# A change to a kernel

A Trainium2 kernel in Tile for eight cores. Each change is traced through the code before it is run; then its result is given, and at the end why.

## The kernel

This version passes the check below. Lines that stand in the diff are not repeated here, as marked.

~~~python
import numpy as np
import concourse.bass as bass
import concourse.tile as tile
from concourse import mybir
from concourse.masks import make_identity
ACT = mybir.ActivationFunctionType
OP = mybir.AluOpType
AX = mybir.AxisListType
F32 = mybir.dt.float32
BF = mybir.dt.bfloat16
P = 128
NG = 16
GS = 4
H = 8
D = 256
SHIFT = 39.6
ALL8 = ("core_a", "core_b", "hbm")
def input_shard_spec():
    return {
        "x": (ALL8, None, None),
        "adj": (ALL8, None, None),
        "L1_gnn_fc_w": (None, ALL8),
        "L1_gnn_fc_b": (ALL8,),
        "L1_gnn_fp_w": (ALL8, None),
    }
def kernel(tc, ins, outs):
# ... lines 27 to 33 stand in the diff
        tc.tile_pool(name="io", bufs=1) as io,
# ... lines 35 to 311 stand in the diff
~~~

## The check

Each version is built for the chip and then run in the instruction-level simulator with its race detector on. The run must end, and the outputs must be finite and agree with the reference within bounds. A version can fail by a data race, a semaphore race, a deadlock, NaN or inf, wrong values, a read of memory that it has not written, or a refusal by the build. The simulator fills memory that was never written with NaN and refuses most reads of bytes that still belong to an earlier tile. Tile gives a tile its slot at its first write; tiles of one tag take their slots in the order in which the code first writes them, while other ready work may be reordered; a deadlock over slots is found when the kernel is built.

## Change 1, to the kernel above

~~~diff
--- before.py
+++ after.py
@@ -27,7 +27,8 @@
     nc = tc.nc
     x, adj, out = ins["x"], ins["adj"], outs[0]
     groups = [list(range(8))]
-    MC = D + 2
+    MQ = D + 2
+    MC = D + 4
     PS = bass.MemoryType.PSUM
     with (
         tc.tile_pool(name="const", bufs=1) as cp,
@@ -35,277 +36,422 @@
         tc.tile_pool(name="work", bufs=2) as wk,
         tc.tile_pool(name="dram", bufs=2, space=bass.MemoryType.DRAM) as dp,
         tc.tile_pool(name="ps", bufs=1, space=PS) as ps,
+        tc.manual_schedule(),
     ):
+        NW = NG // GS
+        xv = x.rearrange("g n d -> n g d")
+        av = adj.rearrange("g n m -> n g m")
+        ov = out.rearrange("(r g) n d -> n r g d", r=8)
+        xs = [io.tile([P, GS, D], BF, name=f"x{G}") for G in range(NW)]
+        ads = [io.tile([P, GS, P], BF, name=f"a{G}") for G in range(NW)]
+        fcw = cp.tile([P, 2, D], BF, name="fcw")
+        fpx = cp.tile([P, 2, MQ], BF, name="fpx")
+        fcb = cp.tile([P, 2], BF, name="fcb")
+        w0 = cp.tile([P, 2, D], BF, name="w0")
+        b0 = cp.tile([P, D], BF, name="b0")
+        fpbc = cp.tile([P, 2], BF, name="fpbc")
+        qkb = cp.tile([P, 2], BF, name="qkb")
+        nc.sync.dma_start(out=fcw[:], in_=ins["L1_gnn_fc_w"].rearrange("(c p) d -> p c d", p=P))
+        nc.scalar.dma_start(out=fpx[:, :, D:D + 1], in_=ins["L1_gnn_q_w"].rearrange("(c p) d -> p c d", p=P))
+        nc.sync.dma_start(out=fpx[:, :, 0:D], in_=ins["L1_gnn_fp_w"].rearrange("(c p) d -> p c d", p=P))
+        nc.scalar.dma_start(out=fpx[:, :, D + 1:D + 2], in_=ins["L1_gnn_k_w"].rearrange("(c p) d -> p c d", p=P))
+        nc.sync.dma_start(out=xs[0][:], in_=xv[:, 0:GS, :])
+        nc.scalar.dma_start(out=fcb[:], in_=ins["L1_gnn_fc_b"].rearrange("(c p) -> p c", p=P))
+        nc.sync.dma_start(out=ads[0][:], in_=av[:, 0:GS, :])
+        nc.sync.dma_start(out=w0[:], in_=ins["L0_gnn_weight"].rearrange("(c p) d -> p c d", p=P))
+        nc.sync.dma_start(out=b0[:], in_=ins["L0_gnn_bias"][:].unsqueeze(0).to_broadcast([P, D]))
+        nc.sync.dma_start(out=xs[1][:], in_=xv[:, GS:2 * GS, :])
+        nc.sync.dma_start(out=ads[1][:], in_=av[:, GS:2 * GS, :])
+        nc.sync.dma_start(out=fpbc[:], in_=ins["L1_gnn_fp_b"].rearrange("(c p) -> p c", p=P))
+        nc.sync.dma_start(out=qkb[:, 0:1], in_=ins["L1_gnn_q_b"][:].unsqueeze(0).to_broadcast([P, 1]))
+        nc.sync.dma_start(out=qkb[:, 1:2], in_=ins["L1_gnn_k_b"][:].unsqueeze(0).to_broadcast([P, 1]))
+        def loads_late():
+            for G in range(2, NW):
+                nc.sync.dma_start(out=xs[G][:], in_=xv[:, G * GS:(G + 1) * GS, :])
+                nc.sync.dma_start(out=ads[G][:], in_=av[:, G * GS:(G + 1) * GS, :])
         ident = cp.tile([P, P], BF, name="ident")
         make_identity(nc, ident[:])
         maskg = cp.tile([P, GS, P], BF, name="maskg")
         maskh = cp.tile([P, H, P], BF, name="maskh")
         mg = cp.tile([P, GS], F32, name="mg")
         mh = cp.tile([P, H], F32, name="mh")
-        nc.vector.reduce_sum(out=mg[:], in_=ident[:, 0:GS * H].rearrange("p (g h) -> p g h", h=H), axis=AX.X)
-        nc.vector.reduce_sum(out=mh[:], in_=ident[:, 0:GS * H].rearrange("p (g h) -> p h g", h=H), axis=AX.X)
-        nc.vector.tensor_copy(maskg[:], mg[:].unsqueeze(2).to_broadcast([P, GS, P]))
-        nc.vector.tensor_copy(maskh[:], mh[:].unsqueeze(2).to_broadcast([P, H, P]))
-        xs, ads = [], []
-        xv = x.rearrange("g n d -> n g d")
-        av = adj.rearrange("g n m -> n g m")
-        for G in range(NG // GS):
-            xt = io.tile([P, GS, D], BF, name=f"x{G}")
-            at = io.tile([P, GS, P], BF, name=f"a{G}")
-            xs.append(xt)
-            ads.append(at)
-        fcw = cp.tile([P, 2, D], BF, name="fcw")
-        fpx = cp.tile([P, 2, MC], BF, name="fpx")
-        fcb = cp.tile([P, 2], BF, name="fcb")
-        w0 = cp.tile([P, 2, D], BF, name="w0")
-        b0 = cp.tile([P, D], BF, name="b0")
-        fpb = cp.tile([P, D], BF, name="fpb")
-        qkb = cp.tile([P, 2], BF, name="qkb")
-        nc.sync.dma_start(out=fcw[:], in_=ins["L1_gnn_fc_w"].rearrange("(c p) d -> p c d", p=P))
-        nc.sync.dma_start(out=xs[0][:], in_=xv[:, 0:GS, :])
-        nc.scalar.dma_start(out=fpx[:, :, 0:D], in_=ins["L1_gnn_fp_w"].rearrange("(c p) d -> p c d", p=P))
-        nc.scalar.dma_start(out=ads[0][:], in_=av[:, 0:GS, :])
-        nc.gpsimd.dma_start(out=fpx[:, :, D:D + 1], in_=ins["L1_gnn_q_w"].rearrange("(c p) d -> p c d", p=P))
-        nc.gpsimd.dma_start(out=fpx[:, :, D + 1:D + 2], in_=ins["L1_gnn_k_w"].rearrange("(c p) d -> p c d", p=P))
-        nc.gpsimd.dma_start(out=fcb[:], in_=ins["L1_gnn_fc_b"].rearrange("(c p) -> p c", p=P))
-        nc.scalar.dma_start(out=w0[:], in_=ins["L0_gnn_weight"].rearrange("(c p) d -> p c d", p=P))
-        nc.sync.dma_start(out=b0[:], in_=ins["L0_gnn_bias"][:].unsqueeze(0).to_broadcast([P, D]))
-        nc.sync.dma_start(out=fpb[:], in_=ins["L1_gnn_fp_b"][:].unsqueeze(0).to_broadcast([P, D]))
-        nc.gpsimd.dma_start(out=qkb[:, 0:1], in_=ins["L1_gnn_q_b"][:].unsqueeze(0).to_broadcast([P, 1]))
-        nc.gpsimd.dma_start(out=qkb[:, 1:2], in_=ins["L1_gnn_k_b"][:].unsqueeze(0).to_broadcast([P, 1]))
-        for G in range(1, NG // GS):
-            nc.sync.dma_start(out=xs[G][:], in_=xv[:, G * GS:(G + 1) * GS, :])
-            nc.sync.dma_start(out=ads[G][:], in_=av[:, G * GS:(G + 1) * GS, :])
-        nhalf = cp.tile([P, NG], F32, name="nhalf")
+        b0h = cp.tile([P, D], BF, name="b0h")
+        fks = [cp.tile([P, 2, P], BF, name=f"fk{i}") for i in range(2)]
+        rsns = [cp.tile([P, P], BF, name=f"rsn{i}") for i in range(2)]
+        nhalf = cp.tile([P, GS], F32, name="nhalf")
         nc.gpsimd.memset(nhalf[:], -0.5)
-        b0h = cp.tile([P, D], BF, name="b0h")
-        nc.vector.tensor_scalar(out=b0h[:], in0=b0[:], scalar1=0.5, scalar2=None, op0=OP.add)
+        for i in range(2):
+            nc.gpsimd.memset(fks[i][:], 0.0)
+            nc.gpsimd.memset(rsns[i][:], 0.0)
+        def consts():
+            nc.vector.reduce_sum(out=mg[:], in_=ident[:, 0:GS * H].rearrange("p (g h) -> p g h", h=H), axis=AX.X)
+            nc.vector.reduce_sum(out=mh[:], in_=ident[:, 0:GS * H].rearrange("p (g h) -> p h g", h=H), axis=AX.X)
+            nc.vector.tensor_copy(maskg[:], mg[:].unsqueeze(2).to_broadcast([P, GS, P]))
+            nc.vector.tensor_copy(maskh[:], mh[:].unsqueeze(2).to_broadcast([P, H, P]))
         fct = cp.tile([P, 2, D], BF, name="fct")
-        ptw = ps.tile([P, 2, D], BF, name="ptw", tag="tp")
-        for dc in range(2):
-            for ic in range(2):
-                nc.tensor.transpose(ptw[:, dc, ic * P:(ic + 1) * P], fcw[:, ic, dc * P:(dc + 1) * P], ident[:])
-        nc.vector.tensor_copy(fct[:], ptw[:])
         fcbb = cp.tile([P, 2, P], BF, name="fcbb")
-        nc.vector.tensor_copy(fcbb[:], fcb[:].unsqueeze(2).to_broadcast([P, 2, P]))
-        msg = cp.tile([P, 3, MC], BF, name="msg")
-        for s in range(3):
-            pm = ps.tile([P, MC], F32, name="pm", tag="v", bufs=2)
+        msg = cp.tile([P, 2, MC], BF, name="msg")
+        mall = cp.tile([P, 8, 2, MC], BF, name="mall")
+        cb = cp.tile([P, D], F32, name="cb")
+        bqk = cp.tile([P, H, 2], F32, name="bqk")
+        def fold():
+            ptw = ps.tile([P, 2, D], BF, name="ptw", tag="tp")
             for dc in range(2):
-                lt = fct[:, dc, s * P:(s + 1) * P] if s < 2 else fcbb[:, dc, :]
-                nc.tensor.matmul(pm[:], lt, fpx[:, dc, :], start=dc == 0, stop=dc == 1)
-            nc.scalar.activation(msg[:, s, :], pm[:], ACT.Copy)
-        mall = cp.tile([P, 8, 3, MC], BF, name="mall")
-        with tc.collective(replica_groups=groups, shared_outs=[mall[:]], sems=1) as cc:
-            (recv,) = cc.sems
-            inc = cc.remote_dma_broadcast_einops(
-                mall[:].rearrange("p r s c -> p r (s c)"), msg[:].rearrange("p s c -> p (s c)"),
-                remote_sem=recv, repeat="R p f -> S p R f")
-            cc.wait_inc(recv, inc, acquire=[mall[:]])
-        cb = cp.tile([P, D], F32, name="cb")
-        nc.vector.reduce_sum(out=cb[:], in_=mall[:, :, 2, 0:D].rearrange("p h o -> p o h"), axis=AX.X)
-        nc.vector.tensor_tensor(out=cb[:], in0=cb[:], in1=fpb[:], op=OP.add)
-        bqk = cp.tile([P, H, 2], F32, name="bqk")
-        nc.vector.tensor_tensor(
-            out=bqk[:], in0=mall[:, :, 2, D:MC], in1=qkb[:].unsqueeze(1).to_broadcast([P, H, 2]), op=OP.add)
-        st = {}
-        def l0(G):
+                for ic in range(2):
+                    nc.tensor.transpose(ptw[:, dc, ic * P:(ic + 1) * P], fcw[:, ic, dc * P:(dc + 1) * P], ident[:])
+            nc.scalar.activation(fct[:], ptw[:], ACT.Copy)
+            nc.scalar.activation(fcbb[:], fcb[:].unsqueeze(2).to_broadcast([P, 2, P]), ACT.Copy)
+            for s in range(2):
+                pm = ps.tile([P, MC], F32, name="pm", tag="v", bufs=2)
+                for dc in range(2):
+                    nc.tensor.matmul(
+                        pm[:, 0:MQ], fct[:, dc, s * P:(s + 1) * P], fpx[:, dc, :], start=dc == 0, stop=dc == 1)
+                for dc in range(2):
+                    nc.tensor.matmul(
+                        pm[:, MQ:MQ + 1], fpx[:, dc, s * P:(s + 1) * P], fcb[:, dc:dc + 1],
+                        start=dc == 0, stop=dc == 1)
+                for dc in range(2):
+                    nc.tensor.matmul(
+                        pm[:, MQ + 1:MC], fcbb[:, dc, :], fpx[:, dc, D + s:D + s + 1],
+                        start=dc == 0, stop=dc == 1)
+                nc.scalar.activation(msg[:, s, :], pm[:], ACT.Copy)
+            with tc.collective(replica_groups=groups, shared_outs=[mall[:]], sems=1) as cc:
+                (recv,) = cc.sems
+                inc = cc.remote_dma_broadcast_einops(
+                    mall[:].rearrange("p r s c -> p r (s c)"), msg[:].rearrange("p s c -> p (s c)"),
+                    remote_sem=recv, repeat="R p f -> S p R f")
+                cc.wait_inc(recv, inc, acquire=[mall[:]])
+        def bias_qk():
+            nc.vector.tensor_tensor(
+                out=bqk[:], in0=mall[:, :, :, MC - 1], in1=qkb[:].unsqueeze(1).to_broadcast([P, H, 2]), op=OP.add)
+        def bias_row():
+            cbc = cp.tile([P, 2], F32, name="cbc")
+            nc.vector.reduce_sum(out=cbc[:], in_=mall[:, :, :, MQ].rearrange("p h c -> p c h"), axis=AX.X)
+            nc.vector.tensor_tensor(out=cbc[:], in0=cbc[:], in1=fpbc[:], op=OP.add)
+            cbb = cp.tile([P, 2, P], BF, name="cbb")
+            nc.vector.tensor_copy(cbb[:], cbc[:].unsqueeze(2).to_broadcast([P, 2, P]))
+            pcb = ps.tile([P, D], F32, name="pcb", tag="sm")
+            for oc in range(2):
+                nc.tensor.matmul(pcb[:, oc * P:(oc + 1) * P], cbb[:, oc, :], ident[:], start=True, stop=True)
+            nc.vector.tensor_copy(cb[:], pcb[:])
+        st = [dict() for _ in range(NW)]
+        def a_stats(G):
+            s = st[G]
             xg, ag = xs[G], ads[G]
-            s = st[G] = {}
             bn = wk.tile([P, GS, 6], F32, name="bn1")
             mv = wk.tile([P, GS, 2], F32, name="mv1")
+            rs1 = s["rs1"] = wk.tile([P, GS], F32, name="rs1")
+            r1 = s["r1"] = wk.tile([P, GS, D], BF, name="r1")
+            amax = s["amax"] = wk.tile([P, GS], F32, name="amax", bufs=3)
             for g in range(GS):
                 nc.vector.bn_stats(bn[:, g, :], xg[:, g, :])
                 nc.vector.bn_aggr(mv[:, g, :], bn[:, g, :])
-            rs1 = wk.tile([P, GS], F32, name="rs1")
-            nc.gpsimd.tensor_scalar(out=rs1[:], in0=mv[:, :, 1], scalar1=1e-5, scalar2=None, op0=OP.add)
-            nc.gpsimd.tensor_tensor(out=rs1[:], in0=rs1[:], in1=nhalf[:, 0:GS], op=OP.pow)
-            r1 = wk.tile([P, GS, D], BF, name="r1")
-            for g in range(GS):
                 nc.vector.tensor_scalar(
                     out=r1[:, g, :], in0=xg[:, g, :], scalar1=mv[:, g, 0:1], scalar2=0.0,
                     op0=OP.subtract, op1=OP.max)
-            amax = wk.tile([P, GS], F32, name="amax", bufs=3)
+            nc.gpsimd.tensor_scalar(out=rs1[:], in0=mv[:, :, 1], scalar1=1e-5, scalar2=None, op0=OP.add)
+            nc.gpsimd.tensor_tensor(out=rs1[:], in0=rs1[:], in1=nhalf[:], op=OP.pow)
             nc.vector.reduce_max(out=amax[:], in_=ag[:], axis=AX.X)
-            dd = wk.tile([P, GS, P], F32, name="dd")
+        def a_prep(G):
+            s = st[G]
+            dd = wk.tile([P, GS, P], F32, name="dd", bufs=1)
             nc.gpsimd.tensor_tensor(
-                out=dd[:], in0=ag[:], in1=amax[:].unsqueeze(2).to_broadcast([P, GS, P]), op=OP.subtract)
-            ab = wk.tile([P, GS, P], BF, name="ab")
+                out=dd[:], in0=ads[G][:], in1=s["amax"][:].unsqueeze(2).to_broadcast([P, GS, P]), op=OP.subtract)
+            is1 = s["is1"] = wk.tile([P, GS], F32, name="is1", bufs=3)
+            gt1 = s["gt1"] = wk.tile([P, GS], F32, name="gt1", bufs=3)
+            nc.gpsimd.tensor_scalar(out=is1[:], in0=s["amax"][:], scalar1=1.0, scalar2=None, op0=OP.is_equal)
+            nc.gpsimd.tensor_scalar(
+                out=gt1[:], in0=s["amax"][:], scalar1=1.0, scalar2=float(np.exp(SHIFT)), op0=OP.is_gt, op1=OP.mult)
+            xb = s["xb"] = wk.tile([P, GS, D], BF, name="xb")
+            nc.gpsimd.tensor_tensor(
+                out=xb[:], in0=xs[G][:], in1=b0h[:].unsqueeze(1).to_broadcast([P, GS, D]), op=OP.add)
+            ab = s["ab"] = wk.tile([P, GS, P], BF, name="ab")
             nc.scalar.activation(ab[:], dd[:], ACT.Exp, scale=1e7)
-            pt = ps.tile([P, 2, GS, P], BF, name="pt", tag="tp")
-            for g in range(GS):
-                nc.tensor.transpose(pt[:, 0, g, :], ag[:, g, :], ident[:])
-            for g in range(GS):
-                nc.tensor.transpose(pt[:, 1, g, :], ab[:, g, :], ident[:])
-            adjt = wk.tile([P, GS, P], BF, name="adjt")
-            nc.vector.tensor_tensor(
-                out=adjt[:], in0=pt[:, 0], in1=rs1[:].unsqueeze(2).to_broadcast([P, GS, P]), op=OP.mult)
-            abt = wk.tile([P, GS, P], BF, name="abt", bufs=3)
-            nc.scalar.activation(abt[:], pt[:, 1], ACT.Copy)
-            is1 = wk.tile([P, GS], F32, name="is1", bufs=3)
-            gt1 = wk.tile([P, GS], F32, name="gt1", bufs=3)
-            nc.gpsimd.tensor_scalar(out=is1[:], in0=amax[:], scalar1=1.0, scalar2=None, op0=OP.is_equal)
-            nc.gpsimd.tensor_scalar(
-                out=gt1[:], in0=amax[:], scalar1=1.0, scalar2=float(np.exp(SHIFT)), op0=OP.is_gt, op1=OP.mult)
-            xb = wk.tile([P, GS, D], BF, name="xb")
+        def a_tr(G):
+            s = st[G]
+            pt = s["pt"] = ps.tile([P, 2, GS, P], BF, name="pt", tag="tp")
+            for g in range(GS):
+                nc.tensor.transpose(pt[:, 0, g, :], ads[G][:, g, :], ident[:])
+            for g in range(GS):
+                nc.tensor.transpose(pt[:, 1, g, :], s["ab"][:, g, :], ident[:])
+        def a_trev(G):
+            s = st[G]
+            adjt = s["adjt"] = wk.tile([P, GS, P], BF, name="adjt")
+            nc.vector.tensor_tensor(
+                out=adjt[:], in0=s["pt"][:, 0], in1=s["rs1"][:].unsqueeze(2).to_broadcast([P, GS, P]), op=OP.mult)
+            abt = s["abt"] = wk.tile([P, GS, P], BF, name="abt", bufs=3)
+            nc.scalar.activation(abt[:], s["pt"][:, 1], ACT.Copy)
+            s["x1"] = wk.tile([P, GS, D], BF, name="x1", bufs=3)
+            s["r2"] = wk.tile([P, GS, D], BF, name="r2")
+            s["bn2"] = wk.tile([P, GS, 6], F32, name="bn2")
+            s["mv2"] = wk.tile([P, GS, 2], F32, name="mv2")
+            s["rs2"] = wk.tile([P, GS], F32, name="rs2", bufs=3)
+            s["r2t"] = wk.tile([P, GS, 2, P], BF, name="r2t")
+            s["hb"] = wk.tile([P, GS, D], F32, name="hb", bufs=3)
+        def a_pa(G, pr):
+            s = st[G]
+            pa = s["pa", pr] = ps.tile([P, 2, 2, P], F32, name="pa", tag="l0", bufs=2)
+            for j in range(2):
+                for ic in range(2):
+                    nc.tensor.matmul(
+                        pa[:, j, ic, :], s["r1"][:, 2 * pr + j, ic * P:(ic + 1) * P], s["adjt"][:, 2 * pr + j, :],
+                        start=True, stop=True)
+        def a_aht(G, pr):
+            s = st[G]
+            aht = s["aht", pr] = wk.tile([P, 2, 2, P], BF, name="aht")
+            nc.scalar.activation(aht[:], s["pa", pr][:], ACT.Copy)
+        def a_po(G, pr):
+            s = st[G]
+            po = s["po", pr] = ps.tile([P, 2, D], F32, name="po", tag="l0", bufs=2)
+            for j in range(2):
+                for ic in range(2):
+                    nc.tensor.matmul(
+                        po[:, j, :], s["aht", pr][:, j, ic, :], w0[:, ic, :], start=ic == 0, stop=ic == 1)
+        def a_x1(G, pr):
+            s = st[G]
+            nc.vector.tensor_tensor(
+                out=s["x1"][:, 2 * pr:2 * pr + 2, :], in0=s["po", pr][:], in1=s["xb"][:, 2 * pr:2 * pr + 2, :],
+                op=OP.add)
+        def a_ln2(G, g):
+            s = st[G]
+            nc.vector.bn_stats(s["bn2"][:, g, :], s["x1"][:, g, :])
+            nc.vector.bn_aggr(s["mv2"][:, g, :], s["bn2"][:, g, :])
+            nc.vector.tensor_scalar(
+                out=s["r2"][:, g, :], in0=s["x1"][:, g, :], scalar1=s["mv2"][:, g, 0:1], scalar2=0.0,
+                op0=OP.subtract, op1=OP.max)
+        def a_rs2(G):
+            s = st[G]
+            nc.gpsimd.tensor_scalar(out=s["rs2"][:], in0=s["mv2"][:, :, 1], scalar1=1e-5, scalar2=None, op0=OP.add)
+            nc.gpsimd.tensor_tensor(out=s["rs2"][:], in0=s["rs2"][:], in1=nhalf[:], op=OP.pow)
+        def a_pr2(G, pr):
+            s = st[G]
+            pr2 = s["pr2", pr] = ps.tile([P, 2, 2, P], BF, name="pr2", tag="tp")
+            for j in range(2):
+                for ic in range(2):
+                    nc.tensor.transpose(pr2[:, j, ic, :], s["r2"][:, 2 * pr + j, ic * P:(ic + 1) * P], ident[:])
+        def a_r2t(G, pr):
+            s = st[G]
+            nc.scalar.activation(s["r2t"][:, 2 * pr:2 * pr + 2], s["pr2", pr][:], ACT.Copy)
+        def a_hb(G):
+            s = st[G]
+            for g in range(GS):
+                nc.gpsimd.tensor_scalar(
+                    out=s["hb"][:, g, :], in0=s["r2"][:, g, :], scalar1=s["rs2"][:, g:g + 1], scalar2=0.0,
+                    op0=OP.mult, op1=OP.add)
             nc.gpsimd.tensor_tensor(
-                out=xb[:], in0=xg[:], in1=b0h[:].unsqueeze(1).to_broadcast([P, GS, D]), op=OP.add)
-            x1 = wk.tile([P, GS, D], BF, name="x1", bufs=3)
-            bn2 = wk.tile([P, GS, 6], F32, name="bn2")
-            mv2 = wk.tile([P, GS, 2], F32, name="mv2")
-            r2 = wk.tile([P, GS, D], BF, name="r2", bufs=3)
-            for pr in range(GS // 2):
-                pa = ps.tile([P, 2, 2, P], F32, name="pa", tag="l0", bufs=2)
-                for j in range(2):
-                    for ic in range(2):
-                        nc.tensor.matmul(
-                            pa[:, j, ic, :], r1[:, 2 * pr + j, ic * P:(ic + 1) * P], adjt[:, 2 * pr + j, :],
-                            start=True, stop=True)
-                aht = wk.tile([P, 2, 2, P], BF, name="aht")
-                nc.scalar.activation(aht[:], pa[:], ACT.Copy)
-                po = ps.tile([P, 2, D], F32, name="po", tag="l0", bufs=2)
-                for j in range(2):
-                    for ic in range(2):
-                        nc.tensor.matmul(po[:, j, :], aht[:, j, ic, :], w0[:, ic, :], start=ic == 0, stop=ic == 1)
-                nc.vector.tensor_tensor(
-                    out=x1[:, 2 * pr:2 * pr + 2, :], in0=po[:], in1=xb[:, 2 * pr:2 * pr + 2, :], op=OP.add)
-            for g in range(GS):
-                nc.vector.bn_stats(bn2[:, g, :], x1[:, g, :])
-                nc.vector.bn_aggr(mv2[:, g, :], bn2[:, g, :])
-                nc.vector.tensor_scalar(
-                    out=r2[:, g, :], in0=x1[:, g, :], scalar1=mv2[:, g, 0:1], scalar2=0.0,
-                    op0=OP.subtract, op1=OP.max)
-            rs2 = wk.tile([P, GS], F32, name="rs2", bufs=3)
-            nc.gpsimd.tensor_scalar(out=rs2[:], in0=mv2[:, :, 1], scalar1=1e-5, scalar2=None, op0=OP.add)
-            nc.gpsimd.tensor_tensor(out=rs2[:], in0=rs2[:], in1=nhalf[:, 0:GS], op=OP.pow)
-            pr2 = ps.tile([P, GS, 2, P], BF, name="pr2", tag="tp")
+                out=s["hb"][:], in0=s["hb"][:], in1=cb[:].unsqueeze(1).to_broadcast([P, GS, D]), op=OP.add)
+        def b_pq(G):
+            s = st[G]
+            pq = s["pq"] = ps.tile([P, GS, H, 2], F32, name="pq", tag="sm")
             for g in range(GS):
                 for ic in range(2):
-                    nc.tensor.transpose(pr2[:, g, ic, :], r2[:, g, ic * P:(ic + 1) * P], ident[:])
-            r2t = wk.tile([P, GS, 2, P], BF, name="r2t", bufs=3)
-            nc.scalar.activation(r2t[:], pr2[:], ACT.Copy)
-            hb = wk.tile([P, GS, D], F32, name="hb", bufs=3)
-            for g in range(GS):
-                nc.gpsimd.tensor_scalar(
-                    out=hb[:, g, :], in0=r2[:, g, :], scalar1=rs2[:, g:g + 1], scalar2=0.0, op0=OP.mult, op1=OP.add)
-            nc.gpsimd.tensor_tensor(
-                out=hb[:], in0=hb[:], in1=cb[:].unsqueeze(1).to_broadcast([P, GS, D]), op=OP.add)
-            s.update(x1=x1, rs2=rs2, r2t=r2t, hb=hb, abt=abt, is1=is1, gt1=gt1)
-        def l1a(G):
-            s = st[G]
-            r2t, rs2 = s["r2t"], s["rs2"]
-            pq = ps.tile([P, GS, H, 2], F32, name="pq", tag="sm")
-            for g in range(GS):
-                for ic in range(2):
-                    nc.tensor.matmul(pq[:, g], r2t[:, g, ic, :], mall[:, :, ic, D:MC], start=ic == 0, stop=ic == 1)
-            kq = wk.tile([P, GS, H, 2], F32, name="kq")
-            nc.vector.tensor_tensor(
-                out=kq[:].rearrange("p g h t -> p g (h t)"), in0=pq[:].rearrange("p g h t -> p g (h t)"),
-                in1=rs2[:].unsqueeze(2).to_broadcast([P, GS, 2 * H]), op=OP.mult)
+                    nc.tensor.matmul(
+                        pq[:, g], s["r2t"][:, g, ic, :], mall[:, :, ic, D:MQ], start=ic == 0, stop=ic == 1)
+        def b_kq(G):
+            s = st[G]
+            kq = s["kq"] = wk.tile([P, GS, H, 2], F32, name="kq")
+            nc.vector.tensor_tensor(
+                out=kq[:].rearrange("p g h t -> p g (h t)"), in0=s["pq"][:].rearrange("p g h t -> p g (h t)"),
+                in1=s["rs2"][:].unsqueeze(2).to_broadcast([P, GS, 2 * H]), op=OP.mult)
             nc.vector.tensor_tensor(
                 out=kq[:].rearrange("p g h t -> p g (h t)"), in0=kq[:].rearrange("p g h t -> p g (h t)"),
                 in1=bqk[:].rearrange("p h t -> p (h t)").unsqueeze(1).to_broadcast([P, GS, 2 * H]), op=OP.add)
-            fk = wk.tile([P, 2, P], BF, name="fk")
-            nc.gpsimd.memset(fk[:], 0.0)
-            eq = wk.tile([P, GS, H], F32, name="eq")
+        def b_exp(G):
+            s = st[G]
+            fk, kq = fks[G % 2], s["kq"]
+            e01 = s["e01"] = wk.tile([P, GS, H], F32, name="e01")
+            eq = s["eq"] = wk.tile([P, GS, H], F32, name="eq")
+            nc.scalar.activation(e01[:], kq[:, :, :, 1], ACT.Exp, scale=0.01)
+            nc.scalar.activation(eq[:], kq[:, :, :, 0], ACT.Exp, scale=0.99)
             nc.scalar.activation(
                 fk[:, 0, 0:GS * H].rearrange("p (g h) -> p g h", h=H), kq[:, :, :, 1], ACT.Exp, scale=0.99)
-            nc.scalar.activation(eq[:], kq[:, :, :, 0], ACT.Exp, scale=0.99)
-            e01 = wk.tile([P, GS, H], F32, name="e01")
-            nc.scalar.activation(e01[:], kq[:, :, :, 1], ACT.Exp, scale=0.01)
+        def b_fk(G):
+            s = st[G]
+            fk, eq = fks[G % 2], s["eq"]
+            gsc = s["gsc"] = wk.tile([P, GS, H], F32, name="gsc")
+            nc.vector.tensor_tensor(
+                out=gsc[:], in0=s["e01"][:], in1=s["rs2"][:].unsqueeze(2).to_broadcast([P, GS, H]), op=OP.mult)
             nc.vector.tensor_tensor(
                 out=eq[:], in0=eq[:], in1=s["is1"][:].unsqueeze(2).to_broadcast([P, GS, H]), op=OP.mult)
             nc.vector.tensor_tensor(
                 out=fk[:, 1, 0:GS * H].rearrange("p (g h) -> p g h", h=H), in0=eq[:],
                 in1=s["gt1"][:].unsqueeze(2).to_broadcast([P, GS, H]), op=OP.add)
-            e01b = wk.tile([P, GS, H], BF, name="e01b")
-            nc.gpsimd.tensor_copy(e01b[:], e01[:])
-            gsc = wk.tile([P, GS, H], F32, name="gsc")
-            nc.vector.tensor_tensor(
-                out=gsc[:], in0=e01[:], in1=rs2[:].unsqueeze(2).to_broadcast([P, GS, H]), op=OP.mult)
-            pf = ps.tile([P, 2, P], BF, name="pf", tag="tp")
+            e01b = s["e01b"] = wk.tile([P, GS, H], BF, name="e01b")
+            nc.gpsimd.tensor_copy(e01b[:], s["e01"][:])
+        def b_pf(G):
+            s = st[G]
+            pf = s["pf"] = ps.tile([P, 2, P], BF, name="pf", tag="tp")
             for j in range(2):
-                nc.tensor.transpose(pf[:, j, :], fk[:, j, :], ident[:])
-            lk = wk.tile([P, GS, P], BF, name="lk")
-            nc.vector.tensor_tensor(
-                out=lk[:], in0=maskg[:], in1=pf[:, 0:1, :].to_broadcast([P, GS, P]), op=OP.mult)
-            rf = wk.tile([P, H, P], BF, name="rf")
-            nc.vector.tensor_tensor(
-                out=rf[:], in0=maskh[:], in1=pf[:, 1:2, :].to_broadcast([P, H, P]), op=OP.mult)
-            en = wk.tile([P, GS, H, P], BF, name="en")
-            psm = ps.tile([P, GS, H], F32, name="psm", tag="sm")
-            for g in range(GS):
-                for hh in range(2):
-                    py = ps.tile([P, 4, P], F32, name="py", tag="y", bufs=2)
-                    nc.tensor.matmul(py[:], lk[:, g, :], rf[:, 4 * hh:4 * hh + 4, :], start=True, stop=True)
-                    nc.vector.scalar_tensor_tensor(
-                        out=en[:, g, 4 * hh:4 * hh + 4, :], in0=py[:], scalar=1.0,
-                        in1=s["abt"][:, g:g + 1, :].to_broadcast([P, 4, P]), op0=OP.max, op1=OP.mult)
-                for h in range(H):
-                    nc.tensor.matmul(psm[:, g, h:h + 1], en[:, g, h, :], e01b[:, g, h:h + 1], start=True, stop=True)
-            rsn = wk.tile([P, P], BF, name="rsn")
-            nc.gpsimd.memset(rsn[:], 0.0)
+                nc.tensor.transpose(pf[:, j, :], fks[G % 2][:, j, :], ident[:])
+        def b_lr(G):
+            s = st[G]
+            lk = s["lk"] = wk.tile([P, GS, P], BF, name="lk")
+            nc.vector.tensor_tensor(
+                out=lk[:], in0=maskg[:], in1=s["pf"][:, 0:1, :].to_broadcast([P, GS, P]), op=OP.mult)
+            rf = s["rf"] = wk.tile([P, H, P], BF, name="rf")
+            nc.vector.tensor_tensor(
+                out=rf[:], in0=maskh[:], in1=s["pf"][:, 1:2, :].to_broadcast([P, H, P]), op=OP.mult)
+            s["en"] = wk.tile([P, GS, H, P], BF, name="en")
+            s["psm"] = ps.tile([P, GS, H], F32, name="psm", tag="sm")
+        def b_py(G, g, hh):
+            s = st[G]
+            py = s["py", g, hh] = ps.tile([P, 4, P], F32, name="py", tag="y", bufs=2)
+            nc.tensor.matmul(py[:], s["lk"][:, g, :], s["rf"][:, 4 * hh:4 * hh + 4, :], start=True, stop=True)
+        def b_en(G, g, hh):
+            s = st[G]
+            nc.vector.scalar_tensor_tensor(
+                out=s["en"][:, g, 4 * hh:4 * hh + 4, :], in0=s["py", g, hh][:], scalar=1.0,
+                in1=s["abt"][:, g:g + 1, :].to_broadcast([P, 4, P]), op0=OP.max, op1=OP.mult)
+        def b_sum(G, g):
+            s = st[G]
+            for h in range(H):
+                nc.tensor.matmul(
+                    s["psm"][:, g, h:h + 1], s["en"][:, g, h, :], s["e01b"][:, g, h:h + 1], start=True, stop=True)
+        def b_rs(G):
+            s = st[G]
+            rsn = rsns[G % 2]
             with nc.allow_low_precision(reason="softmax reciprocal feeds a bf16 matmul operand"):
-                nc.vector.reciprocal(rsn[:, 0:GS * H], psm[:].rearrange("p g h -> p (g h)"))
-            pn = ps.tile([P, P], BF, name="pn", tag="tp")
+                nc.vector.reciprocal(rsn[:, 0:GS * H], s["psm"][:].rearrange("p g h -> p (g h)"))
+            pn = ps.tile([P, P], BF, name="pn", tag="sm")
             nc.tensor.transpose(pn[:], rsn[:], ident[:])
             rst = wk.tile([GS * H, P], BF, name="rst")
             nc.vector.tensor_copy(rst[:], pn[0:GS * H, :])
             rd = dp.tile([GS * H, P], BF, name="rd")
             nc.sync.dma_start(out=rd[:], in_=rst[:])
-            rsb = wk.tile([P, GS, H * P], BF, name="rsb")
+            rsb = s["rsb"] = wk.tile([P, GS, H * P], BF, name="rsb", bufs=1)
             nc.sync.dma_start(
                 out=rsb[:].rearrange("p g f -> p (g f)"),
                 in_=rd[:].rearrange("a b -> (a b)").unsqueeze(0).to_broadcast([P, GS * H * P]))
-            for g in range(GS):
-                nc.vector.tensor_tensor(
-                    out=en[:, g].rearrange("p h n -> p (h n)"), in0=en[:, g].rearrange("p h n -> p (h n)"),
-                    in1=rsb[:, g], op=OP.mult)
-            s.update(en=en, gsc=gsc)
-        def l1b(G):
-            s = st[G]
-            r2t, gsc, en = s["r2t"], s["gsc"], s["en"]
-            for pr in range(GS // 2):
-                vs = []
-                for j in range(2):
-                    g = 2 * pr + j
-                    v = wk.tile([P, H, D], BF, name="v", bufs=6)
-                    for hp in range(H // 2):
-                        pv = ps.tile([P, 2, D], F32, name="pv", tag="v", bufs=2)
-                        for ic in range(2):
-                            nc.tensor.matmul(
-                                pv[:], r2t[:, g, ic, :], mall[:, 2 * hp:2 * hp + 2, ic, 0:D],
-                                start=ic == 0, stop=ic == 1)
-                        for k in range(2):
-                            h = 2 * hp + k
-                            nc.scalar.activation(v[:, h, :], pv[:, k, :], ACT.Copy, scale=gsc[:, g, h:h + 1])
-                    vs.append(v)
-                pav = ps.tile([P, 2, D], F32, name="pav", tag="l0", bufs=2)
-                for j in range(2):
-                    for h in range(H):
-                        nc.tensor.matmul(
-                            pav[:, j, :], en[:, 2 * pr + j, h, :], vs[j][:, h, :], start=h == 0, stop=h == H - 1)
-                t = wk.tile([P, 2, D], F32, name="t")
-                nc.vector.tensor_tensor(out=t[:], in0=pav[:], in1=s["hb"][:, 2 * pr:2 * pr + 2, :], op=OP.add)
-                th = t
-                nc.scalar.activation(th[:], t[:], ACT.Tanh, scale=0.5)
-                o = wk.tile([P, 2, D], BF, name="o", bufs=3)
-                nc.vector.scalar_tensor_tensor(
-                    out=o[:], in0=th[:], scalar=0.5, in1=s["x1"][:, 2 * pr:2 * pr + 2, :], op0=OP.mult, op1=OP.add)
-                idx = G * 2 + pr
-                ev = io.tile([P, 8, 2, D], BF, name="ev", bufs=4)
-                with tc.collective(replica_groups=groups, shared_outs=[ev[:]], sems=1) as cc:
-                    (recv,) = cc.sems
-                    inc = cc.remote_dma_broadcast_einops(
-                        ev[:].rearrange("p r g d -> p r (g d)"), o[:].rearrange("p g d -> p (g d)"),
-                        remote_sem=recv, repeat="R p f -> S p R f")
-                    cc.wait_inc(recv, inc, acquire=[ev[:]])
-                ov = out.rearrange("(r g) n d -> n r g d", r=8)
-                for j in range(2):
-                    nc.sync.dma_start(out=ov[:, :, 2 * idx + j, :], in_=ev[:, :, j, :])
-        l0(0)
-        for G in range(NG // GS):
-            l1a(G)
-            if G + 1 < NG // GS:
-                l0(G + 1)
-            l1b(G)
+        def b_norm(G, g):
+            s = st[G]
+            e = s["en"][:, g].rearrange("p h n -> p (h n)")
+            nc.vector.tensor_tensor(out=e, in0=e, in1=s["rsb"][:, g], op=OP.mult)
+        def v_mm(G, g, hp):
+            s = st[G]
+            if hp == 0:
+                s["v", g] = wk.tile([P, H, D], BF, name="v", bufs=8)
+            pv = s["pv", g, hp] = ps.tile([P, 2, D], F32, name="pv", tag="v", bufs=2)
+            for ic in range(2):
+                nc.tensor.matmul(
+                    pv[:], s["r2t"][:, g, ic, :], mall[:, 2 * hp:2 * hp + 2, ic, 0:D],
+                    start=ic == 0, stop=ic == 1)
+        def v_ev(G, g, hp):
+            s = st[G]
+            for k in range(2):
+                h = 2 * hp + k
+                nc.scalar.activation(
+                    s["v", g][:, h, :], s["pv", g, hp][:, k, :], ACT.Copy, scale=s["gsc"][:, g, h:h + 1])
+        def c_av(G, g):
+            s = st[G]
+            pr, j = divmod(g, 2)
+            if j == 0:
+                s["pav", pr] = ps.tile([P, 2, D], F32, name="pav", tag="l0", bufs=2)
+            for h in range(H):
+                nc.tensor.matmul(
+                    s["pav", pr][:, j, :], s["en"][:, g, h, :], s["v", g][:, h, :], start=h == 0, stop=h == H - 1)
+        def c_t(G, pr):
+            s = st[G]
+            t = s["t", pr] = wk.tile([P, 2, D], F32, name="t")
+            nc.vector.tensor_tensor(out=t[:], in0=s["pav", pr][:], in1=s["hb"][:, 2 * pr:2 * pr + 2, :], op=OP.add)
+        def c_tanh(G, pr):
+            t = st[G]["t", pr]
+            nc.scalar.activation(t[:], t[:], ACT.Tanh, scale=0.5)
+        def c_o(G, pr):
+            s = st[G]
+            o = s["o", pr] = wk.tile([P, 2, D], BF, name="o", bufs=3)
+            nc.vector.scalar_tensor_tensor(
+                out=o[:], in0=s["t", pr][:], scalar=0.5, in1=s["x1"][:, 2 * pr:2 * pr + 2, :],
+                op0=OP.mult, op1=OP.add)
+        def c_send(G, pr):
+            s = st[G]
+            ev = s["ev", pr] = io.tile([P, 8, 2, D], BF, name="ev", bufs=4)
+            with tc.collective(replica_groups=groups, shared_outs=[ev[:]], sems=1) as cc:
+                (recv,) = cc.sems
+                inc = cc.remote_dma_broadcast_einops(
+                    ev[:].rearrange("p r g d -> p r (g d)"), s["o", pr][:].rearrange("p g d -> p (g d)"),
+                    remote_sem=recv, repeat="R p f -> S p R f")
+                cc.wait_inc(recv, inc, acquire=[ev[:]])
+        def c_out(G, pr):
+            idx = G * 2 + pr
+            for j in range(2):
+                nc.sync.dma_start(out=ov[:, :, 2 * idx + j, :], in_=st[G]["ev", pr][:, :, j, :])
+        events = []
+        def at(t, fn, *a):
+            events.append((t, len(events), fn, a))
+        def stage_a(G, t):
+            at(t, a_tr, G)
+            at(t + 0.6, a_trev, G)
+            at(t + 1.5, a_pa, G, 0)
+            at(t + 1.8, a_aht, G, 0)
+            at(t + 2.0, a_pa, G, 1)
+            at(t + 2.5, a_aht, G, 1)
+            at(t + 2.9, a_po, G, 0)
+            at(t + 3.4, a_x1, G, 0)
+            at(t + 3.6, a_po, G, 1)
+            at(t + 4.1, a_x1, G, 1)
+            for g in range(GS):
+                at(t + 4.2 + 0.6 * g, a_ln2, G, g)
+            at(t + 5.6, a_pr2, G, 0)
+            at(t + 6.0, a_r2t, G, 0)
+            at(t + 6.6, a_rs2, G)
+            at(t + 7.0, a_pr2, G, 1)
+            at(t + 7.4, a_r2t, G, 1)
+            at(t + 7.6, a_hb, G)
+        def stage_b(G, t, step):
+            at(t, b_pq, G)
+            at(t + 0.3, b_kq, G)
+            at(t + 0.7, b_exp, G)
+            at(t + 1.2, b_fk, G)
+            at(t + 1.7, b_pf, G)
+            at(t + 2.0, b_lr, G)
+            for i in range(8):
+                g, hh = divmod(i, 2)
+                tt = t + 2.6 + step * i
+                at(tt, b_py, G, g, hh)
+                at(tt + 0.3, b_en, G, g, hh)
+                if hh:
+                    at(tt + 1.3, b_sum, G, g)
+            at(t + 2.6 + step * 7 + 1.4, b_rs, G)
+        def stage_v(G, t, step):
+            for u in range(16):
+                g, hp = divmod(u, 4)
+                at(t + step * u, v_mm, G, g, hp)
+                at(t + step * u + 0.5, v_ev, G, g, hp)
+        def stage_c(G, t, step):
+            for g in range(GS):
+                at(t + 0.6 * g, b_norm, G, g)
+                at(t + 0.8 + step * g, c_av, G, g)
+                if g % 2:
+                    tt = t + 0.8 + step * g + 1.2
+                    at(tt, c_t, G, g // 2)
+                    at(tt + 0.6, c_tanh, G, g // 2)
+                    at(tt + 1.2, c_o, G, g // 2)
+                    at(tt + 1.5, c_send, G, g // 2)
+                    at(tt + 7.0, c_out, G, g // 2)
+        at(2.9, fold)
+        at(3.0, consts)
+        at(3.2, lambda: nc.vector.tensor_scalar(
+            out=b0h[:], in0=b0[:], scalar1=0.5, scalar2=None, op0=OP.add))
+        at(3.7, a_stats, 0)
+        at(4.0, a_prep, 0)
+        stage_a(0, 7.0)
+        at(10.0, loads_late)
+        at(8.5, a_stats, 1)
+        at(8.6, a_prep, 1)
+        at(12.5, bias_qk)
+        at(14.0, bias_row)
+        T = [15.0, 30.0, 49.0, 68.0, 84.0]
+        for k in range(-1, NW):
+            t = T[k + 1]
+            if k + 1 < NW:
+                stage_b(k + 1, t, 1.1)
+                stage_v(k + 1, t + 1.8, 0.9)
+            if k >= 0:
+                stage_c(k, t + 0.5, 2.0)
+            if k + 2 < NW:
+                stage_a(k + 2, t + 5.0)
+            if k + 3 < NW:
+                at(t + 13.0, a_stats, k + 3)
+                at(t + 14.5, a_prep, k + 3)
+        for _, _, fn, a in sorted(events, key=lambda e: e[:2]):
+            fn(*a)
~~~

### Trace

1. The diff, hunk by hunk.
 - Hunk 1: `MC` becomes 260, and `MQ` = 258 takes the old meaning.
 - Hunk 2, head: `tc.manual_schedule()` joins the `with`, so the traced order becomes each engine's queue order. Loads move from gpsimd to sync and scalar. `fks` and `rsns` are zeroed once. `nhalf` shrinks to GS columns.
 - Hunk 2, `fold`, `bias_qk`, `bias_row`: the message is [P,2,260] with two bias columns, and `cb` is built through a matmul in tag "sm".
 - Hunk 2, `a_*`, `b_*`, `v_*`, `c_*`: the old l0, l1a and l1b are cut into pieces. `pn` moves to tag "sm", `pr2` is halved, `dd` and `rsb` get bufs=1, `v` gets 8, `r2` and `r2t` drop to 2.
 - Hunk 2, tail: events sorted by time emit the pieces.

2. Does the new fold hold the right numbers? `pm[:, 0:MQ]` takes `fct` against 258 columns of `fpx`. Column 258 is the sum over d of fp_w[d,o]·fc_b[d], with partition o in block s. Column 259 uses `fcbb` against `fpx[:, dc, D + s:D + s + 1]`: the q bias for s=0 and the k bias for s=1, equal on all partitions. So `mall[:, :, :, MC - 1]` is [P,8,2], the shape of `bqk`. `pq` reads `D:MQ`, two columns per head, as before.

3. Three accumulation groups share the `pm` bank (1040 bytes of 2048). Can a later start harm an earlier group? The Trainium skill says a first matmul clears the bank's bits, not its data. Each group runs dc=0 then dc=1 before the next starts, so no partial sum is open.

4. `bias_row`: `cbc[p,c]` sums heads and adds `fpbc`, loaded as `(c p) -> p c`. With `cbb` as stationary operand and `ident` as moving one, pcb[m, oc·128+n] = cbc[n,oc]. That is the old row, broadcast over partitions, with one extra bf16 rounding of a small bias; `fpb` was bf16 already. No sign of a value error.

5. Do the moved loads break a DMA rule? The skill ties casts to GpSimd. `fpb`, `b0`, `xs` and `fpx[:, :, 0:D]` were already loaded into BF tiles from sync or scalar in the passing version. The dtypes of `q_w`, `k_w`, `fc_b`, `q_b` and `k_b` are not printed; the uniform BF loads suggest no cast. Some risk stays here.

6. The event times. A: G0 at 7, G1 at 20, G2 at 35, G3 at 54. B: 15, 30, 49, 68. V: 16.8, 31.8, 50.8, 69.8. C: 30.5, 49.5, 68.5, 84.5. Stats: 3.7, 8.5, 28, 43. Prep: 4.0, 8.6, 29.5, 44.5.

7. Is anything read before it is traced as written? `b0h` is written at 3.2 and read by prep 0 at 4.0. `bqk` is written at 12.5 and read at 15.3. `cb` is written at 14.0 and read by `a_hb` 0 at 14.6. `maskg` is written at 3.0 and read at 17.0. xs[2] is loaded at 10.0 and read at 28. Inside A, the x1 halves come at t+3.4 and t+4.1 and the first ln2 at t+4.2; `pr2` 0 at t+5.6 needs ln2 of g=1 at t+4.8, and `pr2` 1 at t+7.0 needs g=3 at t+6.0. `rs2` comes at t+6.6. `gsc` 0 is written at 16.2 and first used by `v_ev` at 17.3. All writers precede.

8. Tag "tp", one bank. `ptw` ends inside fold. `pt` 0 lives 7.0–7.6, `pr2` 12.6–13.0 and 14.0–14.4, `pf` 16.7–17.0, `pt` 1 20–20.6, `pr2` 25.6–26 and 27–27.4, `pf` 1 31.7–32, `pt` 2 35–35.6. The last is `pf` 3, 69.7–70. No two overlap.

9. Tag "sm", one bank. `psm` is made in `b_lr`, but its first write is `b_sum` at t+5.0. `pq` is finished at t+0.3. The last `b_sum` is at t+11.6 and `b_rs` at t+11.7; there the reciprocal is the last read of `psm` before `pn` is written. `pcb` ends inside its function. No cycle.

10. Tag "l0", two banks, is the tightest. In C0 `pav` 1 lives 35.3–38.5. A2 puts `pa` 0 at 36.5–36.8, `pa` 1 at 37.0–37.5, `po` 0 at 37.9–38.4 and `po` 1 at 38.6–39.1. Never more than two are live. Would strict rotation make `pa` 1 wait for `pav` 1, whose reader comes later in order? Slots come from a free pool, so `pa` 1 takes the bank `pa` 0 gave up. C1 with A3 repeats it: `pav` 1 54.3–57.5 and `po` 1 at 57.6.

11. Tag "y": written at tt, read at tt+0.3, period 1.1. Tag "v": period 0.9, read at +0.5. PSUM adds to 1+1+2+2+2 = 8 banks.

12. SBUF rotation. `r2t` 2 is first written at 41.0, and `r2t` 0 is last read by `v_mm` at 30.3. `r2t` 3 at 60 follows 45.3. `en` 2 at 51.9 follows `c_av` at 37.3; `en` 3 at 70.9 follows 56.3. `rsb`: written 26.7, read through 32.3; written 41.7, read through 51.3; written 60.7, read through 70.3; written 79.7. `v` of G=2 at 51.3 reuses tiles done at 37.3. `x1` 3 at 57.4 follows `c_o` at 39.7. `r1` 3 at 43 follows 22. `xb` 3 at 44.5 follows 24.1. `abt` 3 at 54.6 follows 25.6. `dd` is read inside its own `a_prep`. Every old reader is issued before the new first write.

13. Persistent `fks` and `rsns`: columns 32 to 127 stay zero from the memsets, and columns 0 to 31 are rewritten whole for each G. fk 0 is reused at 49.7, after its transposes at 16.7; Tile tracks that dependency.

14. Collectives: the ninth (first C2) is on `ev`, sent at 74; the first `ev` tile's `c_out` is at 41.5. All cores trace the same order, so a wait in a queue meets a send issued earlier on every peer. Each collective takes `recv` from its own `cc.sems`. The internals of ready signals are unprinted.

15. Operand rules: gpsimd ops touch only SBUF tiles. DVE ops have at most one PSUM input. ScalarE writes SBUF only. Sizes come to roughly 20 + 44 + 114 KiB per partition, under 208.

16. Weighing: no certain fault is found. The riskiest access is `pa` in tag "l0" during C0 and C1, closed by `pa` 0's read in `a_aht` before `pa` 1. The residual risks are a slot deadlock there and the moved small loads. The forecast is a pass.

Verdict before the run: it passes the check (chance of passing: 79 in 100).

### Result

The version passed the check.

## Why change 1 passed

A near version deadlocked:

~~~text
concourse.bass_interp.DeadlockException: Deadlock detected!
Tile pn_555 (needed by I-556, InstMatmult from kernel.py::315) is waiting for a slot of tag 'tp' of pool 'ps' (bufs=1); all of that tag's slots are held by pr2_530.
If the tiles on a line above must be live at the same time, raise bufs= for their tag or give some of them another tag.
Core 0, ins I-558, InstTensorCopy from kernel.py::317 deadlocked waiting for instruction I-556, InstMatmult from kernel.py::315 to complete in instruction I-558
Core 0, ins I-560, InstDMACopy from kernel.py::319 deadlocked waiting for instruction I-558, InstTensorCopy from kernel.py::317 to complete in instruction I-560
[cut]
~~~

From that version to this one (the hunks that bear on the fault; 3 others are left out):

~~~diff
--- before.py
+++ after.py
@@ -220,16 +222,15 @@
         def a_rs2(G):
             s = st[G]
-            nc.vector.tensor_scalar(
-                out=s["rs2"][:], in0=s["mv2"][:, :, 1], scalar1=1e-5, scalar2=-0.5, op0=OP.add, op1=OP.pow)
+            nc.gpsimd.tensor_scalar(out=s["rs2"][:], in0=s["mv2"][:, :, 1], scalar1=1e-5, scalar2=None, op0=OP.add)
+            nc.gpsimd.tensor_tensor(out=s["rs2"][:], in0=s["rs2"][:], in1=nhalf[:], op=OP.pow)
         def a_pr2(G, pr):
             s = st[G]
-            if pr == 0:
-                s["pr2"] = ps.tile([P, GS, 2, P], BF, name="pr2", tag="tp")
-            for g in (2 * pr, 2 * pr + 1):
+            pr2 = s["pr2", pr] = ps.tile([P, 2, 2, P], BF, name="pr2", tag="tp")
+            for j in range(2):
                 for ic in range(2):
-                    nc.tensor.transpose(s["pr2"][:, g, ic, :], s["r2"][:, g, ic * P:(ic + 1) * P], ident[:])
+                    nc.tensor.transpose(pr2[:, j, ic, :], s["r2"][:, 2 * pr + j, ic * P:(ic + 1) * P], ident[:])
         def a_r2t(G, pr):
             s = st[G]
-            nc.scalar.activation(s["r2t"][:, 2 * pr:2 * pr + 2], s["pr2"][:, 2 * pr:2 * pr + 2], ACT.Copy)
+            nc.scalar.activation(s["r2t"][:, 2 * pr:2 * pr + 2], s["pr2", pr][:], ACT.Copy)
         def a_hb(G):
             s = st[G]
@@ -312,5 +313,5 @@
             with nc.allow_low_precision(reason="softmax reciprocal feeds a bf16 matmul operand"):
                 nc.vector.reciprocal(rsn[:, 0:GS * H], s["psm"][:].rearrange("p g h -> p (g h)"))
-            pn = ps.tile([P, P], BF, name="pn", tag="tp")
+            pn = ps.tile([P, P], BF, name="pn", tag="sm")
             nc.tensor.transpose(pn[:], rsn[:], ident[:])
             rst = wk.tile([GS * H, P], BF, name="rst")
~~~

Under `tc.manual_schedule()` the order of the events is the order of each engine's queue, so the last read of a tile with one slot must not depend on work that stands behind the first write of the next tile of its tag. The code and the message decide this.

The near version allocated one `pr2` per stage A, for both pairs. By this version's event offsets (the near version's are not printed), its first transposes stood at T+10.6 and its last read, `a_r2t` for pr 1, at T+12.4. `b_rs` stands at T + 2.6 + 7.7 + 1.4 = T+11.7, between them, and its `pn` had `tag="tp"`. The message says `pn_555` waits for a slot of 'tp' (bufs=1) held by `pr2_530`; the release needs every read of `pr2`, and the read for pr 1 needs the transposes of pr 1, which by these times stand behind I-556 in TensorE's queue. The build found this, so there was no program.

This version changes two things in tag 'tp'. `pn` takes `tag="sm"`, where `psm` gets its last matmul at T+11.6 and its last read is the reciprocal just before `pn`. `pr2` is one tile per pair, live T+10.6 to 11.0 and T+12.0 to 12.4, so 'tp' would be free at T+11.7 as well. Either edit alone looks enough on these times; neither was run alone. The printed move of `rs2` to gpsimd does not touch this overlap.

On a chip. No chip run of this version is shown, and a pass in the simulator leaves that open.

The trace in hindsight. Steps 8 and 9 decided it: they list the 'tp' lifetimes and show that the reciprocal is the last read of `psm` "before `pn` is written". Step 16 names `pa` in "l0" as riskiest, whereas the near version broke on `pn` and `pr2`. The l0 times, given in step 10, recount correctly.

Step 14 is false in "the ninth (first C2)": fold makes one collective and C0 and C1 make four, so the first of C2 is the sixth; its times 74 and 41.5 are right. That step's "a wait in a queue" is loose too: `cc.wait_inc` executes nothing, and the readers of `ev`, the `c_out` DMAs, wait for the count.

Step 5 guessed at unprinted dtypes. The pass settles that doubt and the l0 deadlock doubt for the build and simulator.

To carry over. When a Tile kernel is put under a manual schedule, work out for each one-slot tag the time from first write to last read of every tile, and check that no other tile of that tag is first written inside it, the interleaved stages included.
